# A change to a kernel

A Trainium2 kernel in Tile. Each change is traced through the code before it is run; then its result is given, and at the end why.

## The inputs

From the reference program:

~~~python
kernel_name = 'mk_xattn_ffn_d1_seqx_r4_6fd75a'
~~~

The reference program's inputs, by name, type and shape:

~~~text
x: float32 [1, 2048, 256]
ctx_1024: float32 [1, 1601, 256]
mask_BxS2_bk0: bool [1, 1601]
L0_xattn_ln_x_g: float32 [256]
L0_xattn_ln_x_b: float32 [256]
L0_xattn_ln_l_g: float32 [256]
L0_xattn_ln_l_b: float32 [256]
L0_xattn_q_gamma: float32 [64]
L0_xattn_k_gamma: float32 [64]
L0_xattn_W_q: float32 [256, 256]
L0_xattn_W_kv: float32 [256, 512]
L0_xattn_W_out: float32 [256, 256]
L0_xattn_b_out: float32 [256]
L0_ffn_w1: float32 [1024, 256]
L0_ffn_conv_w: float32 [1024, 1, 3]
L0_ffn_conv_b: float32 [1024]
L0_ffn_w2: float32 [256, 1024]
~~~

## The kernel

This version passes the check below. Parts that the changes do not touch are left out, as marked.

~~~python
import math
from contextlib import ExitStack
import concourse.bass as bass
import concourse.tile as tile
from concourse import mybir
from concourse.bass import ts
from concourse.masks import make_identity
from concourse._compat import with_exitstack
F32 = mybir.dt.float32
BF16 = mybir.dt.bfloat16
I32 = mybir.dt.int32
U8 = mybir.dt.uint8
AF = mybir.ActivationFunctionType
ALU = mybir.AluOpType
AX = mybir.AxisListType
PSUM = bass.MemoryType.PSUM
P = 128
FMAX = 3.4028234663852886e38
MAGIC = 12582912.0
LN_EPS = 1e-5
LAG = 30.0
RMS_EPS = 1e-8
QUANT_EPS = 1e-5
# ... lines 24 to 46 left out
):
    nc = tc.nc
    _, NL, D = x.shape
    NX = latent_ctx.shape[1]
    DH = q_gamma.shape[0]
    H = D // DH
    NPAIR = H * DH // P
    ND = D // P
    HID = w1.shape[0]
    NH = HID // P
    NQB = NL // P
    G = 256
    QPG = G // P
    NG = NL // G
    QW = 512
    NU = NL // QW
    NSUB = QW // P
# ... lines 64 to 67 left out
    NCB = (NX + P - 1) // P
    NLB = NL // P
    NKB = NCB + NLB
    NK = NKB * P
    const = ctx.enter_context(tc.tile_pool(name="const", bufs=1))
    sm = ctx.enter_context(tc.tile_pool(name="sm", bufs=4))
    ident = const.tile([P, P], F32, name="ident")
    make_identity(nc, ident)
    ident16 = const.tile([P, P], BF16, name="ident16")
    nc.vector.tensor_copy(ident16, ident)
    ones = const.tile([P, P], F32, name="ones")
    nc.gpsimd.memset(ones, 1.0)
    ones16 = const.tile([P, P], BF16, name="ones16")
    nc.vector.memset(ones16, 1.0)
    neg_half = const.tile([P, 2 * H], F32, name="neg_half")
    nc.gpsimd.memset(neg_half, -0.5)
    def inverse_root(x, floor, op, rows, shape, gpsimd=nc.gpsimd):
        gpsimd.tensor_scalar(x, x, floor, None, op)
        e = neg_half[:rows, : shape[-1]] if len(shape) == 1 else neg_half[
            :rows, : shape[0] * shape[1]
        ].rearrange("p (a b) -> p a b", a=shape[0])
        gpsimd.tensor_tensor(x, x, e, ALU.pow)
    wo_sb = const.tile([P, ND, D], F32, name="wo_sb")
    bo_sb = const.tile([P, D], F32, name="bo_sb")
    w1T = const.tile([P, ND, HID], BF16, name="w1T")
    w2T = const.tile([P, NH, D], BF16, name="w2T")
    cw_sb = const.tile([P, NH, 3], F32, name="cw_sb")
    cb_sb = const.tile([P, NH], F32, name="cb_sb")
    w_mean = const.tile([P, 2], F32, name="w_mean")
    maskc = const.tile([P, NCB], F32, name="maskc")
    OFF = 1
    xq_all = const.tile([P, ND, NL + 2 * OFF], BF16, name="xq_all")
    units1 = const.tile([P, NQB], F32, name="units1")
    for edge in (OFF - 1, OFF + NL):
        nc.gpsimd.memset(xq_all[:, :, edge : edge + 1], 0.0)
    q_un = [const.tile([P, NPAIR * QW], F32, name=f"q_un{g}") for g in range(NU)]
    qT = [t.rearrange("p (j q) -> p j q", j=NPAIR) for t in q_un]
    x1 = [q_un[qb // NSUB].rearrange("p (s d) -> p s d", d=D)[:, qb % NSUB, :] for qb in range(NQB)]
    NC = QW // 32
    sel = const.tile([P, NC], F32, name="sel")
# ... lines 108 to 110 left out
    second = const.tile([P, 1], F32, name="second")
# ... lines 112 to 115 left out
    keys = att.enter_context(tc.tile_pool(name="keys", bufs=1))
    kT = keys.tile([P, NPAIR, NK], F32, name="kT")
    v_sb = keys.tile([P, NKB, D], F32, name="v_sb")
# ... lines 119 to 121 left out
    mxp = att.enter_context(tc.tile_pool(name="mxp", bufs=1 if behind is None else 2))
    ps_1 = ctx.enter_context(tc.tile_pool(name="ps_1", bufs=1, space=PSUM))
    loop_ps = ExitStack()
    ps_b = loop_ps.enter_context(tc.tile_pool(name="ps_b", bufs=3, space=PSUM))
    ps_o = loop_ps.enter_context(tc.tile_pool(name="ps_o", bufs=1, space=PSUM))
    def big(name):
        return ps_b.tile([P, 2, 512], F32, tag="big", name=name)
    def bank(name, shape, dtype=F32):
        return ps_1.tile(shape, dtype, tag="bank", name=name)
    def halves(hh):
        return slice(hh * DH, (hh + 1) * DH)
    class InOrder:
        def __init__(self, engine):
            self.engine = engine
        def __getattr__(self, name):
            def call(*args, **kwargs):
                return tc.keep_in_program_order(getattr(self.engine, name)(*args, **kwargs))
            return call
    tensor, vector = InOrder(nc.tensor), InOrder(nc.vector)
    scalar, gpsimd = InOrder(nc.scalar), InOrder(nc.gpsimd)
    units = [(g, pr) for g in range(NU) for pr in range(NPAIR)]
    looked = [NCB] if behind is not None else [*range(NCB, NKB), *range(NCB)]
    NLK = len(looked)
    mxs = {}
    if behind is not None:
        near = const.tile([P, len(units)], F32, name="near")
    def raw_scores(u, j, st, start=True):
        g, pr = units[u]
        for hh in range(2):
            tensor.matmul(
                st[:, hh, :], kT[halves(hh), pr, ts(j, P)], qT[g][halves(hh), pr, :],
                start=start, stop=True,
            )
    def look(u, n):
# ... lines 156 to 158 left out
        if behind is not None:
            mxs[u] = mxp.tile([P, 1], F32, tag="mxs", name="mxs")
# ... lines 161 to 164 left out
        if n == 0:
            mxs[u] = mxp.tile([P, 2, NC, NLK], F32, tag="mxs", name="mxs")
        if j < NCB:
            sg = mxp.tile([P, 2, QW], F32, tag="sg", name="sg")
# ... lines 169 to 180 left out
    def column_maxima(u):
        if behind is not None:
            m = sm.tile([P, P], F32, tag="m4", name="m4", bufs=2)
            vector.tensor_copy(m, mxs.pop(u).to_broadcast([P, P]))
            return m
        m1 = sm.tile([P, 2 * NC], F32, tag="m1", name="m1", bufs=2)
        vector.tensor_reduce(
            m1, mxs.pop(u).rearrange("p h c j -> p (h c) j"), AX.X, ALU.max
        )
        m4 = sm.tile([P, 4, 2 * NC], F32, tag="m4", name="m4", bufs=2)
        vector.tensor_copy(m4, m1.unsqueeze(1).to_broadcast([P, 4, 2 * NC]))
        return m4
    def transpose_maxima(m4):
        tp = bank("tpm", [P, 2, P])
        tensor.transpose(
            tp[:, 0, :], m4 if behind is not None else m4.rearrange("p a b -> p (a b)"), ident
        )
        return tp
    def row_maxima(tp):
        if behind is not None:
            nm = sm.tile([P, 1], F32, tag="nm", name="nm", bufs=2)
            vector.tensor_reduce(nm, tp[:, 0, :], AX.X, ALU.max, negate=True)
            return tp, nm, None
        nm = sm.tile([P, 32], F32, tag="nm", name="nm", bufs=2)
        hi = sm.tile([P, 32], BF16, tag="hi", name="hi", bufs=2)
# ... lines 206 to 211 left out
    def place_maxima(u, tp, nm, hi):
        if behind is not None:
            bias = sm.tile([P, NCB + 1], F32, tag="bias", name="bias", bufs=2)
# ... lines 215 to 220 left out
        rows = sm.tile([P, NC, 32], BF16, tag="rows", name="rows", bufs=2)
# ... lines 222 to 226 left out
    with tc.tile_pool(name="pro", bufs=1, side="right") as pro, tc.tile_pool(
        name="pw", bufs=2, side="right"
    ) as pw:
# ... lines 230 to 236 left out
        def load(i):
            latent, t0, nb, rows = groups[i]
            t = pw.tile([P, 4, D], F32, tag="tok", name="tok", bufs=8)
            if latent:
                nc.sync.dma_start(t, x_t[:, t0 // P : t0 // P + 4, :])
            else:
                nc.sync.dma_start(
                    t[:rows, :nb, :],
                    latent_ctx[0, t0 : t0 + nb * rows, :].rearrange("(b p) d -> p b d", p=rows),
                )
            toks[i] = t
        load(0)
        load(1)
        def column(name, src, engine):
            t = pro.tile([P, ND], F32, name=name)
            engine.dma_start(t, src.rearrange("(c p) -> p c", p=P))
            return t
        def head_column(name, src):
            t = pro.tile([P, 1], F32, name=name)
            for i in range(P // DH):
                nc.sync.dma_start(t[i * DH : (i + 1) * DH, :], src.rearrange("(d o) -> d o", o=1))
            return t
        lg, lb = column("lg", ln_l_g, nc.scalar), column("lb", ln_l_b, nc.scalar)
        wq_sb = pro.tile([P, ND, D], F32, name="wq_sb")
        nc.scalar.dma_start(wq_sb, w_q.rearrange("(c p) o -> p c o", p=P))
        wkv_sb = pro.tile([P, ND, 2 * D], F32, name="wkv_sb")
# ... lines 263 to 265 left out
        mask8c = pro.tile([P, NCB], U8, name="mask8c")
# ... lines 267 to 285 left out
        def measure(i):
            latent, _, nb, rows = groups[i]
            t = toks[i]
            st = pw.tile([P, 4, 6], F32, tag="st", name="st")
            mv = pw.tile([P, 4, 2], F32, tag="mv", name="mv", bufs=3)
            rs = pw.tile([P, 4], F32, tag="rs", name="rs", bufs=3)
# ... lines 292 to 303 left out
        def normalize(i):
            _, _, nb, rows = groups[i]
            t = toks[i]
            mv, rs = moments.pop(i)
            for b in range(nb):
                vector.tensor_scalar(
                    t[:rows, b, :], t[:rows, b, :], mv[:rows, b, 0:1], rs[:rows, b : b + 1],
                    ALU.subtract, ALU.mult,
                )
        feats = {}
        def to_features(i):
# ... lines 315 to 318 left out
            feats[i] = pw.tile([P, ND, 512], F32, tag="feat", name="feat")
# ... lines 320 to 332 left out
        def head_norm(src, nb, rows, gamma, dst):
            raw = pw.tile([P, 2, D], F32, tag="raw", name="raw", bufs=4)
            sq = pw.tile([P, 2, D], F32, tag="sq", name="sq")
            ss = pw.tile([P, 2, H], F32, tag="ss", name="ss", bufs=4)
# ... lines 337 to 343 left out
            inverse_root(s, RMS_EPS * RMS_EPS, ALU.max, rows, (nb, H), gpsimd)
            def scale():
                raw_h = raw[:rows, :nb, :].rearrange("p b (h d) -> p b h d", d=DH)
                vector.tensor_tensor(
                    raw_h, raw_h, s.unsqueeze(3).to_broadcast([rows, nb, H, DH]), ALU.mult
                )
            def place():
                tp = ps_o.tile([P, NPAIR, 2 * P], F32, tag="ot", name="tph")
                for b in range(nb):
                    for j in range(NPAIR):
                        tensor.transpose(
                            tp[:, j, b * rows : (b + 1) * rows], raw[:rows, b, ts(j, P)],
                            ident[:rows, :rows],
                        )
                scalar.activation(dst, tp[:, :, : nb * rows], AF.Copy, scale=gamma)
            to_scale.append(scale)
            to_place.append(place)
        def project_kv(j, nb, rows, feat, c0):
            kv = big("kv")
            for b in range(nb):
                for c in range(ND):
                    tensor.matmul(
                        kv[:rows, b, :], feat[:, c, c0 + b * rows : c0 + (b + 1) * rows],
                        wkv_sb[:, c, :], start=(c == 0), stop=(c == ND - 1),
                    )
            head_norm(
                kv[:rows, :nb, :D], nb, rows, kg, kT[:, :, j * P : j * P + nb * rows]
            )
            scalar.copy(v_sb[:rows, j : j + nb, :], kv[:rows, :nb, D:])
        def project_q(qb, feat, c0):
            qp = big("qp")[:, :, :D]
            for b in range(2):
                for c in range(ND):
                    tensor.matmul(
                        qp[:, b, :], feat[:, c, c0 + b * P : c0 + (b + 1) * P], wq_sb[:, c, :],
                        start=(c == 0), stop=(c == ND - 1),
                    )
            g, s = divmod(qb, NSUB)
            head_norm(qp, 2, P, qg, qT[g][:, :, s * P : (s + 2) * P])
        def parts(i):
            latent, t0, nb, rows = groups[i]
            feat = feats.pop(i)
            for b in range(0, nb, 2):
                if latent:
                    yield lambda b=b: project_q(t0 // P + b, feat, b * P)
                n = min(2, nb - b)
                j = t0 // P + b + (NCB if latent else 0)
                yield lambda j=j, n=n, b=b: project_kv(j, n, rows, feat, b * P)
        w_parts = [[], []]
        def fetch_weights():
            for i, w in enumerate((w1, w2)):
                src = w.rearrange("(k a p) d -> p k a d", p=P, k=2)
                for k in range(2):
                    t = pro.tile([P, 4 * D], F32, name=f"w_sb{i}{k}")
                    nc.sync.dma_start(t.rearrange("p (a d) -> p a d", d=w.shape[1]), src[:, k])
                    w_parts[i].append(t)
        def weight_steps(i):
            part = pro.tile([P, 2], F32, name=f"part{i}")
            wr = pro.tile([P, 1], F32, name=f"wr{i}")
            wi = pro.tile([P, NH * D], BF16, name=f"wi{i}")
# ... lines 404 to 421 left out
            for k in range(ND):
# ... lines 423 to 427 left out
                if i == 0:
                    vector.tensor_copy(w1T[:, k, :], tp.rearrange("p n r -> p (n r)"))
                else:
                    vector.tensor_copy(w2T[:, :, ts(k, P)], tp)
                yield
        weight_work = [step for i in range(2) for step in [weight_steps(i)] * 6]
        maxima_work = []
        if NLK == 1:
            box = {}
            maxima_work += [
                lambda: look(0, 0), lambda: box.update(m=column_maxima(0)),
                lambda: box.update(m=transpose_maxima(box["m"])),
                lambda: place_maxima(0, *row_maxima(box["m"])),
            ]
        measure(0)
# ... lines 443 to 445 left out
        load_rest()
        for i in range(len(groups)):
            pieces = list(parts(i))
            for n, part in enumerate(pieces):
                part()
                if len(to_scale) > 1:
                    to_scale.pop(0)()
                if (i, n) == (0, 0):
                    vector.tensor_scalar(qg, qg, DH ** -0.5, None, ALU.mult)
                elif i > len(groups) - NL // 512 and weight_work:
                    next(weight_work.pop(0))
                if n == 0 and i + 1 in moments:
                    normalize(i + 1)
                if n == (len(pieces) == 4):
                    if i + 1 < len(groups):
                        to_features(i + 1)
                    if i + 2 < len(groups):
                        measure(i + 2)
                if len(to_place) > 2:
                    to_place.pop(0)()
                if (i, n) == (2, 0):
                    vector.tensor_scalar(maskc, mask8c, FMAX, -FMAX, ALU.mult, ALU.add)
                if i > 1 and maxima_work:
                    maxima_work.pop(0)()
                if n == len(pieces) - 1 > 0 and i + 2 < len(groups):
                    normalize(i + 2)
        early = []
        while to_scale:
            to_scale.pop(0)()
        for step in weight_work:
            next(step)
        if NLK == 1:
            for j in first_beat:
                st = big("st")
                raw_scores(0, j, st)
                early.append(st)
                while len(early) > 1 and to_place:
                    to_place.pop(0)()
        while to_place:
            to_place.pop(0)()
        if NLK > 1:
            for n in range(NLK):
                look(0, n)
            place_maxima(0, *row_maxima(transpose_maxima(column_maxima(0))))
    plan = {}
    FRONT, MID, END, LATE = range(4)
    def at(k, call, when):
        plan.setdefault((k, when), []).append(call)
    def quant_scales(amax, n, vector=nc.vector):
        vector.tensor_scalar(amax, amax, QUANT_EPS, None, ALU.max)
        sc = sm.tile([P, QPG], F32, tag="qsc", name="qsc")
        vector.reciprocal(sc[:, :n], amax)
        vector.tensor_scalar(sc[:, :n], sc[:, :n], 127.0, None, ALU.mult)
        return sc
    def product_units(amax, i):
        vector.tensor_scalar(amax, amax, w_mean[:, i : i + 1], 1.0 / 127.0, ALU.mult, ALU.mult)
    def as_rows(cols, n):
        cm = sm.tile([P, QPG, P], F32, tag="cm", name="cm", bufs=3)
        for i in range(n):
            gpsimd.tensor_scalar(cm[:, i, :], ones, cols[:, i : i + 1], None, ALU.mult)
        return cm
    def repeat_rows(tp, cm):
        for i in range(QPG):
            tensor.transpose(tp[:, i, :], cm[:, i, :], ident)
    wk = ctx.enter_context(tc.tile_pool(name="wk", bufs=1, side="right"))
    ptp = ctx.enter_context(tc.tile_pool(name="ptp", bufs=6, side="right"))
    acp = ctx.enter_context(tc.tile_pool(name="acp", bufs=2, side="right"))
    with att:
        def scores(u, j):
            st = big("st")
            if behind is not None:
                raw_scores(u, j, st)
                return st
            rows = shifts[u]
            for hh in range(2):
                tensor.matmul(
                    st[:, hh, :], ones16[halves(hh), :], rows[halves(hh), :],
                    start=True, stop=False,
                )
            raw_scores(u, j, st, start=False)
            return st
        def exponential(u, j, st):
            pt = ptp.tile([P, 2, QW], F32, tag="pt", name="pt")
            if behind is not None:
                i = min(j, NCB)
                bias = shifts[u][:, i : i + 1]
            else:
                bias = maskc[:, j : j + 1] if j < NCB else 0.0
            scalar.activation(pt, st, AF.Exp, bias=bias)
            return pt
        def attend(u, j, pt, ot, first, last):
            g, pr = units[u]
            for hh in range(2):
                h = 2 * pr + hh
                tensor.matmul(
                    ot[halves(hh), :], v_sb[:, j, h * DH : (h + 1) * DH], pt[:, hh, :],
                    start=first, stop=last,
                )
        def add_dma(dst, src, first):
            if first:
                gpsimd.dma_start(dst, src)
            else:
                gpsimd.dma_start(dst, src, accum_op=ALU.add)
        def add_up(u, b, n, pt, sums):
            acc, acd, acv = sums
            if (n == 0 or (n == 1 and b % 2)) and (u < len(units) - 1 or b < NB - 3):
                i = 3 * (b // 2) + b % 2 + n
                add_dma(sums[i % 2], pt, i < 2)
            elif b == 0 and n == 1:
                vector.tensor_copy(acv, pt)
            else:
                vector.tensor_tensor(acv, acv, pt, ALU.add)
        def finish_unit(k, u, sums, dst):
            box = {}
            acc, acd, acv = sums
            end = u == len(units) - 1
            def join(part):
                vector.tensor_tensor(acv, acv, part, ALU.add)
            def denominators():
                box["dn"] = bank("dn", [P, QW])
                sum_rows(box["dn"], [acv])
            def divide():
                box["r"] = wk.tile([P, QW], F32, tag="r", name="r")
                vector.reciprocal(box["r"], box["dn"])
                vector.tensor_tensor(dst, dst, box["r"], ALU.mult)
            at(k - 2 if end else k + 1, lambda: join(acc), FRONT)
            at(k - 1 if end else k + 2, lambda: join(acd), FRONT)
# ... lines 573 to 576 left out
        def sum_rows(dn, terms):
            for n, term in enumerate(terms):
                for hh in range(2):
                    tensor.matmul(
                        dn[halves(hh), :], ones[:, :DH], term[:, hh, :],
                        start=(n == 0), stop=(n == len(terms) - 1),
                    )
        def compare(u, r):
            if behind is None:
                return
            within = wk.tile([P, QW], BF16, tag="within", name="within")
            vector.tensor_scalar(within, r, math.exp(LAG), None, ALU.is_le)
            vector.scalar_tensor_tensor(within, r, math.exp(-LAG), within, ALU.is_ge, ALU.mult)
            vector.tensor_reduce(near[:, u : u + 1], within, AX.X, ALU.min)
        def block_steps(qb, oT, sub, po):
            box = {}
            def project_out():
                box["po"] = po()
                for c in range(ND):
                    tensor.matmul(
                        box["po"], oT[:, c, ts(sub, P)], wo_sb[:, c, :],
                        start=(c == 0), stop=(c == ND - 1),
                    )
            def residual():
                vector.tensor_tensor(x1[qb], box["po"], x1[qb], ALU.add)
                st = sm.tile([P, 6], F32, tag="st3", name="st3")
                box["mv"] = sm.tile([P, 2], F32, tag="mv3", name="mv3")
                vector.bn_stats(st, x1[qb])
                vector.bn_aggr(box["mv"], st)
            def inverse_deviation():
                inverse_root(box["mv"][:, 1:2], LN_EPS, ALU.add, P, (1,), gpsimd)
            def normalize():
                box["y"] = wk.tile([P, D], F32, tag="y", name="y")
                vector.tensor_scalar(
                    box["y"], x1[qb], box["mv"][:, 0:1], box["mv"][:, 1:2], ALU.subtract, ALU.mult
                )
                vector.tensor_reduce(
                    units1[:, qb : qb + 1], box["y"], AX.X, ALU.max, apply_absolute_value=True
                )
                box["sc"] = quant_scales(units1[:, qb : qb + 1], 1, vector)
            def quantize():
                vector.tensor_scalar(box["y"], box["y"], box["sc"][:, 0:1], None, ALU.mult)
                box["yq"] = wk.tile([P, D], BF16, tag="yq", name="yq", bufs=2)
                vector.tensor_scalar(box["yq"], box["y"], MAGIC, -MAGIC, ALU.add, ALU.add)
            def transpose():
                t0 = OFF + qb * P
                tp = bank("tpy", [P, 2, P])
                yT = tp[:, 0, :].bitcast(BF16).rearrange("p (c t) -> p c t", c=ND)
                for c in range(ND):
                    tensor.transpose(yT[:, c, :], box["yq"][:, ts(c, P)], ident16)
                tensor.transpose(tp[:, 1, :], box["cm"][:, 0, :], ident)
                scalar.copy(xq_all[:, :, t0 : t0 + P], yT)
                scalar.copy(ib_all[:, 1 + qb * P : 1 + (qb + 1) * P], tp[:, 1, :])
            def bias():
                gpsimd.tensor_tensor(x1[qb], x1[qb], bo_sb, ALU.add)
            def unit_row():
                product_units(units1[:, qb : qb + 1], 0)
                box["cm"] = as_rows(units1[:, qb : qb + 1], 1)
            return (
                bias, project_out, residual, inverse_deviation, normalize, quantize, unit_row,
                transpose,
            )
        def finish_block(k, *args):
            steps = block_steps(*args, lambda: bank("po", [P, D]))
            for n, call in zip((-1, 0, 0, 1, 2, 2, 2, 3), steps):
                at(k + n, call, MID if call is steps[1] else END)
        fp = att.enter_context(tc.tile_pool(name="fp", bufs=1 if behind is None else 2))
        ib_all = fp.tile([P, NL + 2], F32, name="ib_all", bufs=1)
        for edge in (0, NL + 1):
            nc.gpsimd.memset(ib_all[:, edge : edge + 1], 0.0)
        NP = NH // 2
        NC2 = NH // 2
        groups_ = [{} for _ in range(NG)]
        chunk = {}
        where = {
            "ph": big, "py": lambda: big("py")[:, 0, :D],
            "t": lambda: fp.tile([P, G, NC2], F32, tag="t", name="t", bufs=3),
        }
        def hidden(s):
            g, c = s // NP, s % NP * 2
            ph = where["ph"]("ph")
            for j in range(2):
                for k in range(ND):
                    tensor.matmul(
                        ph[:, j, : G + 2], w1T[:, k, ts(c + j, P)],
                        xq_all[:, k, OFF - 1 + g * G : OFF + 1 + g * G + G], start=(k == 0), stop=(k == ND - 1),
                    )
            chunk[s] = {"ph": ph}
        def dequantize(s):
            t0 = s // NP * G
            h = fp.tile([P, 2, G + 2], F32, tag="h", name="h", bufs=2)
            vector.tensor_tensor(
                h, chunk[s]["ph"][:, :, : G + 2],
                ib_all[:, t0 : t0 + G + 2].unsqueeze(1).to_broadcast([P, 2, G + 2]), ALU.mult,
            )
            chunk[s]["h"] = h
        def taps(s):
            c = s % NP * 2
            h = chunk[s]["h"]
            pre = fp.tile([P, 2, G], F32, tag="pre", name="pre", bufs=3)
            side = fp.tile([P, 3, G], F32, tag="side", name="side")
            chunk[s].update(pre=pre, side=side)
            for n, j, tap in ((1, 1, 0), (2, 1, 2), (0, 0, 0)):
                scalar.activation(
                    side[:, n, :], h[:, j, tap : G + tap], AF.Copy,
                    scale=cw_sb[:, c + j, tap : tap + 1],
                )
            for j in range(2):
                vector.tensor_scalar(
                    pre[:, j, :], h[:, j, 1 : G + 1], cw_sb[:, c + j, 1:2], cb_sb[:, c + j : c + j + 1],
                    ALU.mult, ALU.add,
                )
        def last_tap(s):
            c = s % NP * 2
            h, pre, side = chunk[s]["h"], chunk[s]["pre"], chunk[s]["side"]
            gpsimd.tensor_tensor(side[:, 1, :], side[:, 1, :], side[:, 2, :], ALU.add)
            vector.scalar_tensor_tensor(
                pre[:, 0, :], h[:, 0, 2 : G + 2], cw_sb[:, c, 2:3], pre[:, 0, :], ALU.mult, ALU.add
            )
            gpsimd.tensor_tensor(pre, pre, side[:, 0:2, :], ALU.add)
        def silu(s):
            g, c = s // NP, s % NP * 2
            if c % NC2 == 0:
                groups_[g].setdefault("t", []).append(where["t"]())
            t = groups_[g]["t"][-1][:, :, c % NC2 : c % NC2 + 2]
            scalar.activation(t.rearrange("p t c -> p c t"), chunk.pop(s)["pre"], AF.Silu)
        def diagonals(n):
            t = acp.tile([P, 2, QW], F32, tag="ac", name="dg", bufs=3).rearrange("p h q -> p (h q)")
            for i in range(6):
                c, tap = 4 * n + 2 * (i // 3), i % 3
                gpsimd.tensor_scalar(t[:, ts(i, P)], ident, cw_sb[:, c, tap : tap + 1], None, ALU.mult)
                chunk[c, tap] = t[:, ts(i, P)]
        def end_taps(s):
            c = s % NP * 2
            h = chunk[s]["h"]
            pre = fp.tile([P, 2, G], F32, tag="pre", name="pre", bufs=3)
            side = fp.tile([P, 3, G], F32, tag="side", name="side")
            chunk[s].update(pre=pre, side=side)
            scalar.activation(
                pre[:, 1, :], h[:, 1, 1 : G + 1], AF.Identity,
                bias=cb_sb[:, c + 1 : c + 2], scale=cw_sb[:, c + 1, 1:2],
            )
            scalar.activation(side[:, 1, :], h[:, 1, 0:G], AF.Copy, scale=cw_sb[:, c + 1, 0:1])
        def end_convolve(s):
            c = s % NP * 2
            for tap in range(3):
                tensor.matmul(
                    chunk[s]["ph"][:, 0, :G], chunk[c, tap], chunk[s]["h"][:, 0, tap : G + tap],
                    start=(tap == 0), stop=(tap == 2),
                )
        def end_last_tap(s):
            c = s % NP * 2
            h, pre, side = chunk[s]["h"], chunk[s]["pre"], chunk[s]["side"]
            vector.scalar_tensor_tensor(
                pre[:, 1, :], h[:, 1, 2 : G + 2], cw_sb[:, c + 1, 2:3], pre[:, 1, :],
                ALU.mult, ALU.add,
            )
            gpsimd.tensor_tensor(pre[:, 1, :], pre[:, 1, :], side[:, 1, :], ALU.add)
        def end_silu(s, j):
            g, c = s // NP, s % NP * 2
            if c % NC2 == 0 and j == 0:
                groups_[g].setdefault("t", []).append(where["t"]())
            t = groups_[g]["t"][c // NC2][:, :, c % NC2 + j]
            if j == 0:
                scalar.activation(t, chunk[s]["ph"][:, 0, :G], AF.Silu, bias=cb_sb[:, c : c + 1])
            else:
                scalar.activation(t, chunk.pop(s)["pre"][:, 1, :], AF.Silu)
        def magnitudes(g, i):
            b = groups_[g]
            m = fp.tile([P, G], F32, tag="m", name="m", bufs=2)
            vector.tensor_reduce(m, b["t"][i], AX.X, ALU.max, apply_absolute_value=True)
            if i:
                vector.tensor_tensor(m, m, b["m"], ALU.max)
            b["m"] = m
        def columns(g):
            b = groups_[g]
            b["tp"] = bank("tpa", [P, QPG, P])
            for i in range(QPG):
                tensor.transpose(b["tp"][:, i, :], b["m"][:, ts(i, P)], ident)
        def scales(g):
            b = groups_[g]
            b["unit"] = sm.tile([P, QPG], F32, tag="am2", name="am2")
            vector.tensor_reduce(b["unit"], b.pop("tp"), AX.X, ALU.max)
            sc = quant_scales(b["unit"], QPG, vector)
            b["cm"] = as_rows(sc, QPG)
            product_units(b["unit"], 1)
        def scales_spread(g):
            tb = bank("tpb", [P, QPG, P])
            repeat_rows(tb, groups_[g].pop("cm"))
            groups_[g]["tb"] = fp.tile([P, G], F32, tag="tb", name="tb")
            scalar.copy(groups_[g]["tb"], tb.rearrange("p i t -> p (i t)"))
        def rounding(g, i):
            b = groups_[g]
            t = b["t"][i]
            vector.tensor_tensor(
                t, t, b["tb"].unsqueeze(2).to_broadcast([P, G, NC2]), ALU.mult
            )
            if i == 0:
                b["hq"] = fp.tile([P, G, NH], BF16, tag="hq", name="hq", bufs=1)
            vector.tensor_scalar(b["hq"][:, :, ts(i, NC2)], t, MAGIC, -MAGIC, ALU.add, ALU.add)
        def product(g, i):
            b = groups_[g]
            py = where["py"]()
            for c in range(NH):
                tensor.matmul(
                    py, b["hq"][:, ts(i, P), c], w2T[:, c, :], start=(c == 0), stop=(c == NH - 1)
                )
            qb = g * QPG + i
            res = fp.tile([P, D], F32, tag="res", name="res")
            vector.scalar_tensor_tensor(
                res, py, b["unit"][:, i : i + 1], x1[qb], ALU.mult, ALU.add
            )
            nc.sync.dma_start(out_t[:, qb, :], res)
        def feed_forward(g, k, slots, pace=2):
            for n in range(slots):
                s, t = g * NP + n, k + n * pace
                for m, call in (
                    (-1, hidden), (-1, dequantize), (0, taps), (1, last_tap), (3, silu),
                ):
                    at(t + m, lambda call=call, s=s: call(s), LATE)
                if n % 2:
                    at(t + 4, lambda n=n: magnitudes(g, n // 2), LATE)
            if slots < NP:
                return
            t = k + NP * pace
            for m, call in (
                (3, columns), (3, scales), (5, scales_spread), (5, lambda g: rounding(g, 0)),
                (6, lambda g: rounding(g, 1)), (7, lambda g: product(g, 0)),
                (7, lambda g: product(g, 1)),
            ):
                at(t + m, lambda call=call: call(g), LATE)
        NB = len(beats)
        AHEAD = NB - 4 if NLK > 1 else 1
        pts = {}
        def unit_beat(k):
            u, b = divmod(k, NB)
            return (u, b, beats[b]) if u < len(units) else (u, b, [])
        for j in beats[0]:
            pts[0, j] = exponential(0, j, early.pop(0) if early else scores(0, j))
        for g, k in enumerate((30, 48, 56, 68)):
            feed_forward(g, k, NP)
        feed_forward(4, 76, 1)
        at(NB * len(units) - 6, lambda: diagonals(0), LATE)
        at(NB * len(units) - 2, lambda: diagonals(1), LATE)
        oT = mx = ot = sums = None
        for k in range(len(units) * NB):
            u, b, blocks = unit_beat(k)
            v, _, following = unit_beat(k + 1)
            g, pr = units[u]
            ahead = u + 1 < len(units)
            if b == 0:
                if pr == 0:
                    oT = wk.tile([P, NPAIR, QW], F32, tag="oT", name="oT", bufs=2)
                ot = ps_o.tile([P, QW], F32, tag="ot", name="ot")
                sums = [
                    acp.tile([P, 2, QW], F32, tag=t[:2], name=t, bufs=b_)
                    for t, b_ in (("acc", 3), ("acd", 3), ("vec", 2))
                ]
                finish_unit(k + NB, u, sums, oT[:, pr, :])
            if b == NB - 1 and pr == NPAIR - 1:
                nc.sync.dma_start(
                    q_un[g].rearrange("p (s d) -> p s d", d=D), x_t[:, ts(g, NSUB), :]
                )
            for call in plan.pop((k, FRONT), []):
                call()
            for n, j in enumerate(blocks):
# ... lines 843 to 847 left out
            if ahead:
                for n in range(NLK):
                    if NLK > 1 and n * AHEAD // NLK == b:
                        look(u + 1, n)
                if b == AHEAD:
                    mx = column_maxima(u + 1)
            if ahead and b == AHEAD + 2:
                mx = transpose_maxima(mx)
                place_maxima(u + 1, *row_maxima(mx))
            for call in plan.pop((k, MID), []):
                call()
            for n, j in enumerate(blocks):
                attend(u, j, pts.pop((u, j)), ot, (b, n) == (0, 0), (b, n) == (NB - 1, len(blocks) - 1))
            if b == NB - 1:
                vector.tensor_copy(oT[:, pr, :], ot)
            for call in plan.pop((k, END), []):
                call()
            if b == NB - 1 and pr == NPAIR - 1 and ahead:
                for sub in range(NSUB):
                    finish_block(k + 5 + sub, g * NSUB + sub, oT, sub)
            for call in plan.pop((k, LATE), []):
                call()
            if ahead and b == 0 and NLK == 1:
                look(u + 1, 0)
        loop_ps.close()
        ps_h = att.enter_context(tc.tile_pool(name="ps_h", bufs=2, space=PSUM))
        ps_y = att.enter_context(tc.tile_pool(name="ps_y", bufs=3, space=PSUM))
        def y_bank(name):
            return ps_y.tile([P, QW], F32, tag="y", name=name)
        where.update(
            ph=lambda name: ps_h.tile([P, 2, 512], F32, tag="ph", name=name),
            py=lambda: y_bank("py")[:, :D],
            t=lambda: ptp.tile([P, 2, QW], F32, tag="pt", name="t").rearrange(
                "p h q -> p (h q)"
            ).rearrange("p (t c) -> p t c", c=NC2),
        )
        BIAS, PO, RESIDUAL, INVERSE, NORM, QUANT, ROW, TURN = range(8)
        dn = y_bank("dn")
        r = wk.tile([P, QW], F32, tag="r", name="r")
        sum_rows(dn, [*last_pts, sums[2]])
        def divide_part(sub):
            part = oT[:, NPAIR - 1, ts(sub, P)]
            vector.reciprocal(r[:, ts(sub, P)], dn[:, ts(sub, P)])
            vector.tensor_tensor(part, part, r[:, ts(sub, P)], ALU.mult)
        pos = {}
        def po(sub):
            if sub % 2 == 0:
                pos[sub // 2] = y_bank("po")
            return pos[sub // 2][:, ts(sub % 2, D)]
        steps = [
            block_steps(NQB - NSUB + sub, oT, sub, lambda sub=sub: po(sub)) for sub in range(NSUB)
        ]
        def run(sub, *names):
            for n in names:
                steps[sub][n]()
        def head(i):
            if i == 0:
                for sub in range(2):
                    divide_part(sub)
                    run(sub, PO)
                run(0, RESIDUAL, INVERSE)
            if i in (1, 2):
                divide_part(i + 1)
                run(i + 1, PO)
            if 1 <= i <= NSUB:
                run(i - 1, NORM, QUANT, ROW)
                if i < NSUB:
                    run(i, RESIDUAL, INVERSE)
        rest = [call for key in sorted(plan) for call in plan.pop(key)]
        slots = list(range(4 * NP + 1, NG * NP))
        N = len(slots)
        def tick(i):
            if 0 <= i - 2 < N:
                end_silu(slots[i - 2], 1)
            if 0 <= i - 1 < N:
                end_silu(slots[i - 1], 0)
            if i < N:
                dequantize(slots[i])
            if 0 <= i - 1 < N:
                end_last_tap(slots[i - 1])
            if i < N:
                end_taps(slots[i])
            for g in range(4, NG):
                n = i - ((g - 4) * NP - 1)
                if n == 4:
                    magnitudes(g, 0)
                if n == 6:
                    magnitudes(g, 1)
                    columns(g)
                    scales(g)
                if n == 7:
                    scales_spread(g)
                if n == 8:
                    rounding(g, 0)
                    rounding(g, 1)
            if i + 1 < N:
                hidden(slots[i + 1])
            if i < N:
                end_convolve(slots[i])
            if 1 <= i <= NSUB:
                run(i - 1, TURN)
            for g in range(4, NG):
                if i == (g - 4) * NP + 7:
                    product(g, 0)
                    product(g, 1)
        for sub in range(NSUB):
            run(sub, BIAS)
        hidden(slots[0])
        for i in range(N + 6):
            head(i)
            tick(i)
            if i >= 2 and rest:
                rest.pop(0)()
            if i == N:
                compare(len(units) - 1, r)
        assert not rest
    if behind is not None:
        worst = sm.tile([P, 1], F32, tag="worst", name="worst")
        nc.vector.tensor_reduce(worst, near, AX.X, ALU.min)
        nc.vector.tensor_scalar(worst, worst, 0.5, None, ALU.is_lt)
        many = bank("many", [P, 1])
        nc.tensor.matmul(many, ones, worst, start=True, stop=True)
        nc.vector.tensor_copy(behind, many)
@with_exitstack
def kernel_body(ctx: ExitStack, tc: tile.TileContext, *args: bass.AP):
    flags = ctx.enter_context(tc.tile_pool(name="flags", bufs=1))
    behind = flags.tile([P, 1], I32, name="behind")
    layer(tc, *args, behind)
    count = tc.nc.values_load(behind[0:1, 0:1], min_val=0, max_val=P)
    with tc.If(count > 0):
        layer(tc, *args, None)
_INS = [
    'x', 'ctx_1024', 'mask_BxS2_bk0',
    'L0_xattn_ln_x_g', 'L0_xattn_ln_x_b', 'L0_xattn_ln_l_g', 'L0_xattn_ln_l_b',
    'L0_xattn_q_gamma', 'L0_xattn_k_gamma', 'L0_xattn_W_q', 'L0_xattn_W_kv', 'L0_xattn_W_out',
    'L0_xattn_b_out', 'L0_ffn_w1', 'L0_ffn_conv_w', 'L0_ffn_conv_b', 'L0_ffn_w2',
]
_OUTS = [((1, 2048, 256), 'float32')]
def kernel(**inputs):
# ... lines 987 to 990 left out
    from concourse.bass_utils import run_bass_kernel_spmd as _run
    nc = _bacc.Bacc("TRN2", target_bir_lowering=False, num_devices=1)
    arrays, args = {}, []
    for name in _INS:
        a = _np.ascontiguousarray(inputs[name])
        arrays[f"in_{name}_dram"] = a
        args.append(nc.dram_tensor(f"in_{name}_dram", a.shape, _mybir.dt.from_np(a.dtype), kind="ExternalInput").ap())
    for i, (shape, dtype) in enumerate(_OUTS):
        dt = _mybir.dt.from_np(_np.dtype(dtype))
        args.append(nc.dram_tensor(f"out_{i}_dram", shape, dt, kind="ExternalOutput").ap())
    with _tile.TileContext(nc) as tc:
        kernel_body(tc, *args)
    r = _run(nc, [arrays], core_ids=[0])
    got = tuple(r.results[0][f"out_{i}_dram"] for i in range(len(_OUTS)))
    return got[0]
~~~

## The check

Each version is built for the chip and then run in the instruction-level simulator with its race detector on. The run must end, and the outputs must be finite and agree with the reference within bounds. A version can fail by a data race, a semaphore race, a deadlock, NaN or inf, wrong values, a read of memory that it has not written, or a refusal by the build. The simulator fills memory that was never written with NaN and refuses most reads of bytes that still belong to an earlier tile. Tile gives a tile its slot at its first write; tiles of one tag take their slots in the order in which the code first writes them, while other ready work may be reordered; a deadlock over slots is found when the kernel is built.

## Change 1, to the kernel above

~~~diff
--- before.py
+++ after.py
@@ -492,17 +492,19 @@
     def at(k, call, when):
         plan.setdefault((k, when), []).append(call)
     def quant_scales(amax, n, vector=nc.vector):
-        vector.tensor_scalar(amax, amax, QUANT_EPS, None, ALU.max)
+        vector.tensor_scalar(amax, amax, QUANT_EPS, 1.0 / 127.0, ALU.max, ALU.mult)
         sc = sm.tile([P, QPG], F32, tag="qsc", name="qsc")
         vector.reciprocal(sc[:, :n], amax)
-        vector.tensor_scalar(sc[:, :n], sc[:, :n], 127.0, None, ALU.mult)
         return sc
     def product_units(amax, i):
-        vector.tensor_scalar(amax, amax, w_mean[:, i : i + 1], 1.0 / 127.0, ALU.mult, ALU.mult)
-    def as_rows(cols, n):
+        vector.tensor_scalar(amax, amax, w_mean[:, i : i + 1], None, ALU.mult)
+    def as_rows(cols, n, by_scalar=False):
         cm = sm.tile([P, QPG, P], F32, tag="cm", name="cm", bufs=3)
         for i in range(n):
-            gpsimd.tensor_scalar(cm[:, i, :], ones, cols[:, i : i + 1], None, ALU.mult)
+            if by_scalar:
+                scalar.activation(cm[:, i, :], ones, AF.Copy, scale=cols[:, i : i + 1])
+            else:
+                gpsimd.tensor_scalar(cm[:, i, :], ones, cols[:, i : i + 1], None, ALU.mult)
         return cm
     def repeat_rows(tp, cm):
         for i in range(QPG):
@@ -649,7 +651,7 @@
         groups_ = [{} for _ in range(NG)]
         chunk = {}
         where = {
-            "ph": big, "py": lambda: big("py")[:, 0, :D],
+            "ph": big, "py": lambda: big("py")[:, 0, :D], "later": False,
             "t": lambda: fp.tile([P, G, NC2], F32, tag="t", name="t", bufs=3),
         }
         def hidden(s):
@@ -753,40 +755,53 @@
             b["tp"] = bank("tpa", [P, QPG, P])
             for i in range(QPG):
                 tensor.transpose(b["tp"][:, i, :], b["m"][:, ts(i, P)], ident)
-        def scales(g):
+        def scales(g, last=False):
             b = groups_[g]
             b["unit"] = sm.tile([P, QPG], F32, tag="am2", name="am2")
             vector.tensor_reduce(b["unit"], b.pop("tp"), AX.X, ALU.max)
             sc = quant_scales(b["unit"], QPG, vector)
-            b["cm"] = as_rows(sc, QPG)
+            b["cm"] = as_rows(sc, QPG, last)
             product_units(b["unit"], 1)
-        def scales_spread(g):
+        def scales_spread(g, last=False):
             tb = bank("tpb", [P, QPG, P])
             repeat_rows(tb, groups_[g].pop("cm"))
+            if last:
+                groups_[g]["tb"] = tb.rearrange("p i t -> p (i t)")
+                return
             groups_[g]["tb"] = fp.tile([P, G], F32, tag="tb", name="tb")
             scalar.copy(groups_[g]["tb"], tb.rearrange("p i t -> p (i t)"))
-        def rounding(g, i):
+        def rounding(g, i, tokens=slice(0, G)):
             b = groups_[g]
-            t = b["t"][i]
+            t = b["t"][i][:, tokens, :]
             vector.tensor_tensor(
-                t, t, b["tb"].unsqueeze(2).to_broadcast([P, G, NC2]), ALU.mult
-            )
-            if i == 0:
+                t, t, b["tb"][:, tokens].unsqueeze(2).to_broadcast(list(t.shape)), ALU.mult
+            )
+            if "hq" not in b:
                 b["hq"] = fp.tile([P, G, NH], BF16, tag="hq", name="hq", bufs=1)
-            vector.tensor_scalar(b["hq"][:, :, ts(i, NC2)], t, MAGIC, -MAGIC, ALU.add, ALU.add)
+            vector.tensor_scalar(
+                b["hq"][:, tokens, ts(i, NC2)], t, MAGIC, -MAGIC, ALU.add, ALU.add
+            )
         def product(g, i):
             b = groups_[g]
-            py = where["py"]()
+            py = b["py", i] = where["py"]()
             for c in range(NH):
                 tensor.matmul(
                     py, b["hq"][:, ts(i, P), c], w2T[:, c, :], start=(c == 0), stop=(c == NH - 1)
                 )
+        def output(g, i):
+            b = groups_[g]
             qb = g * QPG + i
             res = fp.tile([P, D], F32, tag="res", name="res")
             vector.scalar_tensor_tensor(
-                res, py, b["unit"][:, i : i + 1], x1[qb], ALU.mult, ALU.add
+                res, b.pop(("py", i)), b["unit"][:, i : i + 1], x1[qb], ALU.mult, ALU.add
             )
             nc.sync.dma_start(out_t[:, qb, :], res)
+        outputs = []
+        def end_product(g, i):
+            product(g, i)
+            outputs.append((g, i))
+            if not where["later"]:
+                output(*outputs.pop())
         def feed_forward(g, k, slots, pace=2):
             for n in range(slots):
                 s, t = g * NP + n, k + n * pace
@@ -801,8 +816,8 @@
             t = k + NP * pace
             for m, call in (
                 (3, columns), (3, scales), (5, scales_spread), (5, lambda g: rounding(g, 0)),
-                (6, lambda g: rounding(g, 1)), (7, lambda g: product(g, 0)),
-                (7, lambda g: product(g, 1)),
+                (6, lambda g: rounding(g, 1)), (7, lambda g: end_product(g, 0)),
+                (7, lambda g: end_product(g, 1)),
             ):
                 at(t + m, lambda call=call: call(g), LATE)
         NB = len(beats)
@@ -877,6 +892,7 @@
         where.update(
             ph=lambda name: ps_h.tile([P, 2, 512], F32, tag="ph", name=name),
             py=lambda: y_bank("py")[:, :D],
+            later=True,
             t=lambda: ptp.tile([P, 2, QW], F32, tag="pt", name="t").rearrange(
                 "p h q -> p (h q)"
             ).rearrange("p (t c) -> p t c", c=NC2),
@@ -913,61 +929,76 @@
                 run(i - 1, NORM, QUANT, ROW)
                 if i < NSUB:
                     run(i, RESIDUAL, INVERSE)
+        def flag():
+            compare(len(units) - 1, r)
+            if behind is None:
+                return
+            worst = sm.tile([P, 1], F32, tag="worst", name="worst")
+            vector.tensor_reduce(worst, near, AX.X, ALU.min)
+            vector.tensor_scalar(worst, worst, 0.5, None, ALU.is_lt)
+            many = y_bank("many")[:, :1]
+            tensor.matmul(many, ones, worst, start=True, stop=True)
+            vector.tensor_copy(behind, many)
         rest = [call for key in sorted(plan) for call in plan.pop(key)]
         slots = list(range(4 * NP + 1, NG * NP))
         N = len(slots)
         def tick(i):
+            at_ = {i - ((g - 4) * NP - 1) + (g == NG - 1): g for g in range(4, NG)}
             if 0 <= i - 2 < N:
                 end_silu(slots[i - 2], 1)
             if 0 <= i - 1 < N:
                 end_silu(slots[i - 1], 0)
             if i < N:
                 dequantize(slots[i])
-            if 0 <= i - 1 < N:
+            if i >= N and 0 <= i - 1 < N:
+                end_last_tap(slots[i - 1])
+            if 6 in at_:
+                magnitudes(at_[6], 1)
+                columns(at_[6])
+            while outputs:
+                output(*outputs.pop(0))
+            if 0 <= i - 1 < N and i < N:
                 end_last_tap(slots[i - 1])
             if i < N:
                 end_taps(slots[i])
-            for g in range(4, NG):
-                n = i - ((g - 4) * NP - 1)
-                if n == 4:
-                    magnitudes(g, 0)
-                if n == 6:
-                    magnitudes(g, 1)
-                    columns(g)
-                    scales(g)
-                if n == 7:
-                    scales_spread(g)
-                if n == 8:
-                    rounding(g, 0)
-                    rounding(g, 1)
+            if 6 in at_:
+                scales(at_[6], at_[6] == NG - 1)
+                if at_[6] == NG - 1:
+                    flag()
+            if 7 in at_ and at_[7] != NG - 1:
+                scales_spread(at_[7])
+                rounding(at_[7], 0)
+            if 8 in at_ and at_[8] != NG - 1:
+                rounding(at_[8], 1)
+            if 4 in at_:
+                magnitudes(at_[4], 0)
+            if 7 in at_ and at_[7] == NG - 1:
+                g = at_[7]
+                scales_spread(g, True)
+                for n in range(QPG):
+                    for half in range(2):
+                        rounding(g, half, ts(n, P))
+                    product(g, n)
+                for n in range(QPG):
+                    output(g, n)
             if i + 1 < N:
                 hidden(slots[i + 1])
             if i < N:
                 end_convolve(slots[i])
             if 1 <= i <= NSUB:
                 run(i - 1, TURN)
-            for g in range(4, NG):
-                if i == (g - 4) * NP + 7:
-                    product(g, 0)
-                    product(g, 1)
+            if 8 in at_ and at_[8] != NG - 1:
+                for n in range(QPG):
+                    end_product(at_[8], n)
         for sub in range(NSUB):
             run(sub, BIAS)
         hidden(slots[0])
-        for i in range(N + 6):
+        for i in range(N + 4):
             head(i)
             tick(i)
-            if i >= 2 and rest:
+            if i >= 1 and rest:
                 rest.pop(0)()
-            if i == N:
-                compare(len(units) - 1, r)
-        assert not rest
-    if behind is not None:
-        worst = sm.tile([P, 1], F32, tag="worst", name="worst")
-        nc.vector.tensor_reduce(worst, near, AX.X, ALU.min)
-        nc.vector.tensor_scalar(worst, worst, 0.5, None, ALU.is_lt)
-        many = bank("many", [P, 1])
-        nc.tensor.matmul(many, ones, worst, start=True, stop=True)
-        nc.vector.tensor_copy(behind, many)
+        assert not rest and not outputs
 @with_exitstack
 def kernel_body(ctx: ExitStack, tc: tile.TileContext, *args: bass.AP):
     flags = ctx.enter_context(tc.tile_pool(name="flags", bufs=1))
~~~

### Trace

1. Hunks in order.
 - `quant_scales` folds 1/127 into `amax` and drops the multiply by 127. `product_units` drops its 1/127.
 - `as_rows` gains a ScalarE form writing `cm` (3 slots).
 - `where` gains the key `later`.
 - `scales` and `scales_spread` gain `last`; with `last`, `tb` stays in the PSUM tag `bank` (1 slot).
 - `rounding` takes a token range. `product` is split into `product`, `output` and `end_product`, with a list `outputs`.
 - `feed_forward` calls `end_product`.
 - `where.update` sets `later=True`.
 - `flag` replaces the closing block; `many` moves to the PSUM tag `y` (3 slots).
 - `tick` is reordered, the loop is `N + 4` trips, and `rest` starts at trip 1.

2. Arithmetic. Is every `product_units` fed a value already divided by 127? In blocks, `normalize` calls `quant_scales(units1[...])` and `unit_row` later calls `product_units(units1[...], 0)`. In `scales`, `quant_scales(b["unit"], ...)` precedes `product_units(b["unit"], 1)`. The unit is max(amax, eps)/127 times w_mean, as before. The quantizer's scale is 1/(amax/127) instead of 127/amax, an ulp-level difference that can flip only values near a rounding tie. The largest value still rounds to 127. `as_rows(sc, ...)` reads `sc`, not the changed `amax`. This closes.

3. `as_rows` on ScalarE: `scalar.activation(cm[:, i, :], ones, AF.Copy, scale=cols[:, i : i + 1])`. The scale is an fp32 [128,1] SBUF column, the form `taps` also uses. The Trainium skill's ScalarE page lists the scale as an immediate or a per-partition pointer. Only rows 0 and 1 of `cm` are written, and `repeat_rows` reads exactly QPG = 2. Closed.

4. Constants. The inputs give NL = 2048 and D = 256, so G = 256, NG = 8, QPG = 2. The weight parts `[P, 4 * D]` with k=2 give HID = 1024, NH = 8, NP = 4, NC2 = 4. `slots` is 17..31, so N = 15 and the loop runs i = 0..18.
 The keys of `at_` are i+1 (g4), i-3 (g5), i-7 (g6) and, shifted by one, i-10 (g7). They are always distinct, so no dictionary entry hides another.

5. Trips per group: the key 4/6/7/8 falls at i = 3/5/6/7 for g4, 7/9/10/11 for g5, 11/13/14/15 for g6; for g7, 4/6/7 falls at 14/16/17.
 Is g7 moved ahead of its data? Slots 28 and 29 have indices 11 and 12. `end_silu(slots[12], 1)` runs at the start of tick 14, before `magnitudes(7, 0)` in that tick. Slots 30 and 31 have indices 13 and 14; `end_silu(slots[14], 1)` runs at the start of tick 16, before `magnitudes(at_[6], 1)`. For g4, index 0 finishes at tick 2 and `magnitudes(4, 0)` is at 3; index 2 finishes at 4 and the second is at 5. Every `t` is complete when reduced.

6. `end_last_tap` now has two guards, `i >= N and 0 <= i - 1 < N` and `0 <= i - 1 < N and i < N`. For i = 1..14 the second holds, for i = 15 the first. Each index 0..14 runs once. It still follows `dequantize(i)` (`h` has 2 slots) and precedes `end_taps(i)`, so even a single `side` slot is free for the next write. Closed.

7. `rest`. The line defining `beats` is left out, and part of `finish_unit`. The schedule constants suggest NB = 10: block 2 turns at 2·NB+9 = 29, the trip of the first `hidden`, since k=30 minus 1 is 29. With 80 trips, what remains is g3's `scales_spread` and first `rounding` (81), second `rounding` (82) and two `end_product` (83): five calls, now at i = 1..5 after each tick.
 Does g4's `hq`, one slot, collide? `rounding(4, 0)` is at tick 6, and g3's last product is issued at the end of i = 5. Its matmuls are the last readers, earlier in order, so the slot frees. Before, the pair was 6 and 7, so the one-trip gap is kept. `"hq" not in b` makes one allocation per group, reused by the other half.

8. `bank` (1 slot). TURN uses it at ticks 1..4 and copies it out at once. `scales_spread(3)` comes after tick 1 and is copied by ScalarE. `columns`/`scales` pairs sit at 5, 9, 13, 16, with no other `bank` tile between them; spreads are at 6, 10, 14, 17. At 17, `tb` remains in PSUM until the four roundings; no later call asks for `bank`. No slot cycle arises.

9. `tensor_tensor(t, t, b["tb"][:, tokens]...)` in g7 has one PSUM and one SBUF input. The skill's PSUM page allows at most one PSUM tensor input, which this meets. Shapes: `t` is [128,128,4], `tb` is [128,128] broadcast to the same. The transposes wrote all 256 columns of `tb` first. PE's concurrent products write `y` banks, different banks from `tb`. Closed by the separate tiles.

10. g7's order at tick 17: halves 0 and 1 of tokens 0..127, `product(7, 0)`, halves 0 and 1 of tokens 128..255, `product(7, 1)`, then two outputs. Each product reads `hq[:, ts(i, P), c]` for c = 0..7, both halves of which are written. The second pair of roundings touches other tokens.

11. `y`, three slots, in first-write order: dn, po0, po1, py(3,0), py(3,1), py(4,0), py(4,1), ..., py(6,1), many, py(7,0), py(7,1).
 dn is last read at head(2), po0 at head(1), po1 at head(3). py(3,0) is written at i=4, output at tick 5; py(3,1) at 5, output at 6. g4 is written at 7 and output at 8, g5 at 11 and 12, g6 at 15 and 16. At tick 16 the outputs run before `flag`, so `many` finds a free slot, and py(7,*) at 17 follow both g6 readers. Is a deferred reader ever issued after a writer needing its slot? No: at most two deferred tiles live at once, and each is drained before a third demand after it. No deadlock.

12. Deferred state. `output` reads `b["unit"]` (`am2`, 4 slots, one per group, four trips apart) and `x1[qb]`, both settled. `py` is popped under the key it was stored under. During the main loop `later` is False, so `output(*outputs.pop())` is immediate. The last appends are at 15 and drain at 16; `rest` is empty after i = 5, so the assertion holds.

13. `flag` runs at tick 16, after `r` is complete at head(2). `compare` writes the last column of `near` first; other columns come from earlier units, through lines left out in `finish_unit` that the diff does not touch. `many` takes the matmul with start=True, and the copy fills `behind` before `values_load`. With `behind` None it returns. PSUM remains 1+4+3 banks.

14. Weighing: no fault was met. The riskiest new access is the g7 read of `tb` left in the single `bank` slot, closed by the absence of any later `bank` request after tick 17 and by only one PSUM input. Next is the deferred `py`, closed by draining before `flag`. The forecast is a pass, the residual doubt lying in the left-out `beats`.

Verdict before the run: it passes the check (chance of passing: 88 in 100).

### Result

The version passed the check. It also gave the right result on a Trainium2 chip.

## Why change 1 passed

A near version deadlocked:

~~~text
DeadlockException: Deadlock detected!
Tile hq_4214 (needed by I-4215, InstTensorScalarPtr from kernel.py::138) is waiting for a slot of tag 'hq' (without tag= or offset=, a tile's tag is its name) of pool 'fp' (bufs=1); all of that tag's slots are held by hq_4114.
If the tiles on a line above must be live at the same time, raise bufs= for their tag or give some of them another tag.
  line 1028, in kernel: with _tile.TileContext(nc) as tc:
~~~

From that version to this one:

~~~diff
--- before.py
+++ after.py
@@ -652,5 +652,5 @@
         chunk = {}
         where = {
-            "ph": big, "py": lambda: big("py")[:, 0, :D],
+            "ph": big, "py": lambda: big("py")[:, 0, :D], "later": False,
             "t": lambda: fp.tile([P, G, NC2], F32, tag="t", name="t", bufs=3),
         }
@@ -797,4 +797,10 @@
             )
             nc.sync.dma_start(out_t[:, qb, :], res)
+        outputs = []
+        def end_product(g, i):
+            product(g, i)
+            outputs.append((g, i))
+            if not where["later"]:
+                output(*outputs.pop())
         def feed_forward(g, k, slots, pace=2):
             for n in range(slots):
@@ -811,7 +817,6 @@
             for m, call in (
                 (3, columns), (3, scales), (5, scales_spread), (5, lambda g: rounding(g, 0)),
-                (6, lambda g: rounding(g, 1)), (7, lambda g: product(g, 0)),
-                (7, lambda g: output(g, 0)), (7, lambda g: product(g, 1)),
-                (7, lambda g: output(g, 1)),
+                (6, lambda g: rounding(g, 1)), (7, lambda g: end_product(g, 0)),
+                (7, lambda g: end_product(g, 1)),
             ):
                 at(t + m, lambda call=call: call(g), LATE)
@@ -888,4 +893,5 @@
             ph=lambda name: ps_h.tile([P, 2, 512], F32, tag="ph", name=name),
             py=lambda: y_bank("py")[:, :D],
+            later=True,
             t=lambda: ptp.tile([P, 2, QW], F32, tag="pt", name="t").rearrange(
                 "p h q -> p (h q)"
@@ -937,5 +943,4 @@
         slots = list(range(4 * NP + 1, NG * NP))
         N = len(slots)
-        outputs = []
         def tick(i):
             at_ = {i - ((g - 4) * NP - 1) + (g == NG - 1): g for g in range(4, NG)}
@@ -985,6 +990,5 @@
             if 8 in at_ and at_[8] != NG - 1:
                 for n in range(QPG):
-                    product(at_[8], n)
-                    outputs.append((at_[8], n))
+                    end_product(at_[8], n)
         for sub in range(NSUB):
             run(sub, BIAS)
@@ -993,5 +997,5 @@
             head(i)
             tick(i)
-            if i >= 2 and rest:
+            if i >= 1 and rest:
                 rest.pop(0)()
         assert not rest and not outputs
~~~

The weak point is the tag `hq` of pool `fp`, allocated with `bufs=1`. The code wrapper `keep_in_program_order` fixes the issue order, and the message gives the rule: a tile waits until the one slot is released.

The change moves `rounding(4, 0)` from tick 7 to tick 6. With 80 beats (`beats` is not printed), `rest` holds five calls. `if i >= 1 and rest:` runs them after ticks 1 to 5, so `product(3, 1)`, the last reader of group 3's `hq`, precedes tick 6.

The near version listed `product` and `output` separately: seven calls from `i >= 2`. `product(3, 1)` then came after tick 7, behind `rounding(4, 0)`. The wait closes: VectorE's in-order rounding blocks `dequantize` of tick 7, `end_convolve` of tick 7 needs that `h`, and `product(3, 1)` is behind it on TensorE. The message does not name the groups; `hq_4214` is likely group 4 and `hq_4114` group 3.

Whether both parts are needed is not shown, since neither was run alone: five calls from 2, or seven from 1, put `product(3, 1)` after tick 6, behind `rounding(4, 0)` in the code but ahead of tick 7's `end_convolve` on TensorE, so the chain above would not close in the same way. The kernel before the change ended at 6 with rounding at 7.

The trace in hindsight. Step 7 decided it: five remaining calls after ticks 1 to 5, with `hq` needed at tick 6. Its 80 trips rested on the left-out `beats`; the near version's deadlock on `hq` fits that count.

Step 12 is false in "four trips apart": by step 8's own ticks, `scales` runs at 5, 9, 13 and 16, so the last gap is three. The four `am2` slots still suffice. The pass settles the doubt over `beats` as far as this build goes, and the chip run gave the right result.

To carry over. When a change moves the first write of a `bufs=1` tile earlier in a software pipeline, recount the trip on which a one-call-per-trip queue issues the previous tile's last reader. Splitting one queued call into two delays every later call in that queue.
